# A change to a kernel

A Trainium2 kernel in raw Bass. Each change is traced through the code before it is run; then its result is given, and at the end why.

## The inputs

From the reference program:

~~~python
kernel_name = 'mk_flamingo_gated_d2_seqx_r4_a9d166'
~~~

The reference program's inputs, by name, type and shape:

~~~text
x: float32 [2, 512, 512]
ctx_2048: float32 [2, 1024, 512]
mask_BxS2_bk0: bool [2, 1024]
mask_1xSxS2_ff0: float32 [1, 512, 1024]
g_xattn: float32 [2]
g_ffn: float32 [2]
L0_ffn_w_gate_up: float32 [2816, 512]
L0_ffn_w_down: float32 [512, 1408]
L1_xattn_Wq: float32 [512, 2048]
L1_xattn_bq: float32 [2048]
L1_xattn_Wk: float32 [512, 512]
L1_xattn_bk: float32 [512]
L1_xattn_Wv: float32 [512, 512]
L1_xattn_bv: float32 [512]
L1_xattn_Wo: float32 [2048, 512]
L1_xattn_qn_w: float32 [128]
L1_xattn_kn_w: float32 [128]
L1_ffn_w_gate_up: float32 [4096, 512]
L1_ffn_w_down: float32 [512, 2048]
~~~

## The kernel

This version passes the check below. Parts that the changes do not touch are left out, as marked.

~~~python
from contextlib import ExitStack
from collections import namedtuple
import concourse.bass as bass
from concourse import mybir
P = 128
B, S, D, M = 2, 512, 512, 1024
KD = D // P
TB = S // P
NT = B * TB
MC = M // P
I0 = 1408
IC0 = I0 // P
NH, NKV, HD = 16, 4, 128
GROUP = NH // NKV
# ... lines 15 to 36 left out
def pools(nc, ctx):
    def sb(name, shape, dt=F32):
        return ctx.enter_context(nc.sbuf_tensor(name, shape, dt))
    def ps(name, shape, dt=F32):
        return ctx.enter_context(nc.psum_tensor(name, shape, dt))
    def sem(name):
        return ctx.enter_context(nc.semaphore(name))
    return sb, ps, sem
def overlay(nc, name, shape, dt, size):
    return nc.alloc_sbuf_tensor_at(name, shape, dt, offset=nc.sbuf_base - size)
def shared(nc, sb, sb_v):
    v = sb_v("v", [P, MC, NKV * HD])
    qT = sb("qT", [P, NH, S])
    early_ctxT = overlay(nc, "ctxT0", [P, 2, KD, M], F32R, 4 * NH * S)
# ... lines 51 to 53 left out
def broadcast_row(ap, lo, n):
    return ap[lo:lo + n].rearrange("(a n) -> a n", a=1).broadcast_to([P, n])
# ... lines 56 to 65 left out
def wait_alone(engine, *waits):
    for sem, v in waits:
        engine.wait_ge(sem, v)
    if not all(isinstance(v, int) for _, v in waits):
        engine.nop(nofuse=True)
# ... lines 71 to 73 left out
def setup(nc, g, k):
    with ExitStack() as ctx:
        sb, ps, sem = pools(nc, ctx)
# ... lines 77 to 80 left out
        with nc.Block() as block:
# ... lines 82 to 86 left out
            def _(pool):
                pool.memset(g.ident[:, :], 0.0).then_inc(made, 1)
                pool.wait_ge(made, 1)
                pool.affine_select(out=g.ident[:, :], in_=g.ident[:, :], compare_op=ALU.not_equal, fill=1.0,
                                   base=0, pattern=[[-1, P]], channel_multiplier=1).then_inc(made, 1)
                pool.wait_ge(made, 2)
                pool.tensor_copy(g.ident16[:, :], g.ident[:, :]).then_inc(made, 1)
# ... lines 94 to 98 left out
def load_weights(sp, k, a, w_lands, scores_done, readout_done, ring_done):
# ... lines 100 to 104 left out
    sp.dma_start(late.gate_up, k.w0_gu[16 * P:2 * I0, :].rearrange("(t p) d -> p t d", p=P)).then_inc(w_lands[4], 16)
    sp.wait_ge(*ring_done)
    for i in range(KD):
        sp.dma_start(late.down[i], k.w0_d[i * P:(i + 1) * P, :]).then_inc(w_lands[5], 16)
def late_weights(a):
    high, low = a.landing[:, 0, :], a.landing[:, 1, :]
    rest = a.v[:, :, :].rearrange("p c d -> p (c d)")
    return record(gate_up=high[:, 0:6 * D].rearrange("p (t d) -> p t d", d=D),
                  down=[low[:, 0:I0], low[:, I0:2 * I0], rest[:, I0:2 * I0], rest[:, 0:I0]])
def first_attention(nc, g, k, a, w_lands):
    scale = float(D) ** -0.5
    NPIECE = 2 * KD
    RING = 4
    with ExitStack() as ctx:
        sb, ps, sem = pools(nc, ctx)
# ... lines 120 to 138 left out
        psS = ps("psS", [P, M])
        psX = ps("psX", [P, KD, P])
        psT = ps("psT", [P, 2, 4 * P])
        psO = ps("psO", [P, D])
# ... lines 143 to 173 left out
        with nc.Block() as block:
            @block.sync
            def _(sp):
# ... lines 177 to 180 left out
                for n in range(2 * NPIECE):
                    if n == KD:
                        for b in range(B):
                            sp.dma_start(mask8[:, b, :], k.mask[b:b + 1, :].broadcast_to([P, M])).then_inc(mask_in, 16)
# ... lines 185 to 189 left out
                    src, dst = piece(n // NPIECE, n % NPIECE)
                    sp.dma_start(ring(n, dst[0]), src).then_inc(raw_in[n % RING], 16)
                load_weights(sp, k, a, w_lands, (scores, TB), (read_out, TB), (pool_done, POOL_LN + 2 * (NPIECE - KD)))
            @block.gpsimd
            def _(pool):
                for b in range(B):
# ... lines 196 to 201 left out
                    pool.tensor_scalar(nrs[:, t], nrs[:, t], -scale, 1.0, ALU.mult, ALU.mult).then_inc(pool_done, 1)
                for i in range(KD, NPIECE):
                    n = NPIECE + i
                    src, dst = piece(1, i)
                    pool.wait_ge(raw_in[n % RING], 16 * (n // RING + 1))
                    pool.tensor_scalar(dst[0], ring(n, dst[0]), 1.0, 1.0, ALU.mult, ALU.mult).then_inc(pool_done, 1)
                    pool.wait_ge(pool_done, POOL_LN + 2 * (i - KD) + 1)
                    pool.tensor_tensor(dst[1], ring(n, dst[1]), dst[0].bitcast(F32), ALU.subtract).then_inc(pool_done, 1)
            @block.scalar
            def _(act):
                def split_context(pieces):
                    for i in pieces:
                        src, dst = piece(i // NPIECE, i % NPIECE)
                        act.wait_ge(raw_in[i % RING], 16 * (i // RING + 1))
                        act.activation(dst[0], ring(i, dst[0]), ACT.Copy).then_inc(split_h, 1)
                split_context(range(KD))
                def copy_mask(t):
                    act.wait_ge(masks, 2 * B + 1)
                    act.activation(mask_add[:, :], mask_bias[:, t // TB, :], ACT.Copy).then_inc(mask_set, 1)
                def split_x(t):
                    act.wait_ge(x_turned, t + 1)
                    act.activation(xnT[0][:, :, :], psX[:, :, :], ACT.Copy).then_inc(xT_h, 1)
                def exp(t):
                    act.wait_ge(maxed, t + 1)
                    act.activation(probs[:, :], scored[:, :], ACT.Exp, bias=small[:, 0:1], scale=-1.0,
                                   accum_out=small[:, 1:2]).then_inc(exped, 1)
                def split_p(t):
                    for j in range(2):
                        act.wait_ge(p_turned, 2 * t + j + 1)
                        act.activation(probsT[0][:, 4 * j:4 * j + 4, :].rearrange("p c q -> p (c q)"), psT[:, j, :],
                                       ACT.Copy).then_inc(pT_h, 1)
# ... lines 233 to 252 left out
                with act.Fori(2, NT - 2) as t:
# ... lines 254 to 257 left out
            def _(dve):
# ... lines 259 to 265 left out
                def split_context(pieces):
                    for i in pieces:
                        src, dst = piece(i // NPIECE, i % NPIECE)
                        dve.wait_ge(split_h, i + 1)
                        dve.tensor_tensor(dst[1], ring(i, dst[1]), dst[0].bitcast(F32), ALU.subtract).then_inc(split_l, 1)
                def norm_x(t):
                    dve.tensor_scalar(xn[:, :], g.x[:, t, :], mv[:, t, 0:1], nrs[:, ds(t, 1)] if not isinstance(t, int) else nrs[:, t:t + 1],
# ... lines 273 to 291 left out
                def norm_p(t):
# ... lines 293 to 295 left out
                    dve.tensor_scalar(probs[:, :], probs[:, :], small[:, 2:3], weight[:, ds(t // TB, 1)] if not isinstance(t, int) else weight[:, t // TB:t // TB + 1], ALU.mult, ALU.mult).then_inc(p_normed, 1)
# ... lines 297 to 313 left out
                def step(t, ahead1, ahead2, ahead3):
                    split_p(t)
                    if ahead1:
                        top(t + 1)
                    if ahead2:
                        split_x(t + 2)
                    if ahead1:
                        norm_p(t + 1)
                    dve.wait_ge(read_out, t + 1)
                    dve.tensor_tensor(g.x[:, t, :], g.x[:, t, :], psO[:, :], ALU.add).then_inc(added, 1)
                    if isinstance(t, int) and t < 2:
                        split_context(range(NPIECE + 2 * t, NPIECE + 2 * t + 2))
                    if ahead3:
                        dve.wait_ge(x_turned, t + 3)
                        if isinstance(t, int) and t == 1:
                            dve.wait_ge(pool_done, POOL_LN)
                        norm_x(t + 3)
                step(0, True, True, True)
                statistics(1)
                step(1, True, True, True)
                with dve.Fori(2, NT - 3) as t:
                    step(t, True, True, True)
                step(NT - 3, True, True, False)
                step(NT - 2, True, False, False)
                step(NT - 1, False, False, False)
            @block.tensor
            def _(pe):
                def turn_x(t):
                    pe.wait_ge(normed, t + 1)
                    for c in range(KD):
                        m = pe.transpose(psX[:, c, :], xn[:, c * P:(c + 1) * P], g.ident[:, :])
                    m.then_inc(x_turned, 1)
                def score(t, b):
                    pe.wait_ge(xT_h, t + 1)
                    pe.wait_ge(xT_l, t + 1)
                    if b == 1:
                        pe.wait_ge(split_l, NPIECE + KD)
                    for half in range(2):
                        for c in range(KD):
                            m = mm3(pe, psS[:, half * 512:(half + 1) * 512], [x[:, c, :] for x in xnT],
                                    [x[:, c, half * 512:(half + 1) * 512] for x in cT[b]], c == 0, c == KD - 1)
                    m.then_inc(scores, 1)
                def turn_p(t):
                    pe.wait_ge(p_normed, t + 1)
                    for j in range(2):
                        for c in range(4):
                            kc = 4 * j + c
                            m = pe.transpose(psT[:, j, c * P:(c + 1) * P], probs[:, kc * P:(kc + 1) * P], g.ident[:, :])
                        m.then_inc(p_turned, 1)
                def read(t, b):
                    if isinstance(t, int) and t == 0:
                        pe.wait_ge(split_l, NPIECE)
                    if b == 1:
                        pe.wait_ge(pool_done, POOL_LN + 2 * (NPIECE - KD))
                    for j in range(2):
                        pe.wait_ge(pT_h, 2 * t + j + 1)
                        pe.wait_ge(pT_l, 2 * t + j + 1)
                        if j == 0 and not (isinstance(t, int) and t == 0):
                            pe.wait_ge(added, t)
                        for c in range(4 * j, 4 * j + 4):
                            m = mm3(pe, psO[:, :], [x[:, c, :] for x in probsT], [x[:, c, :] for x in cN[b]], c == 0, c == MC - 1)
                    m.then_inc(read_out, 1)
                turn_x(0)
                pe.wait_ge(split_l, KD)
                score(0, 0)
                turn_x(1)
                def step(t, b, b1, ahead2):
                    turn_p(t)
                    if b1 is not None:
                        score(t + 1, b1)
                    if ahead2:
                        turn_x(t + 2)
                    read(t, b)
                step(0, 0, 0, True)
                with pe.Fori(1, TB - 1) as t:
                    step(t, 0, 0, True)
                step(TB - 1, 0, 1, True)
                with pe.Fori(TB, NT - 2) as t:
                    step(t, 1, 1, True)
                step(NT - 2, 1, 1, False)
                step(NT - 1, 1, None, False)
# ... lines 395 to 413 stand in the diff
        turned = sem("w_turned")
        spread = sem("w_spread")
        kept = sem("w_kept")
        spread_kept = sem("w_spread_kept")
        LAST = NW + ND
        with nc.Block() as block:
            def width(i):
                return I0 if isinstance(i, int) and i >= NW else D
            def source(i):
                if not isinstance(i, int) or i < NH:
                    return a.qT[:, i, :]
                return late.down[i - NW] if i >= NW else late.gate_up[:, i - NH, :]
            @block.vector
            def _(dve):
# ... lines 428 to 439 stand in the diff
                    if isinstance(i, int) and i >= NW:
# ... lines 441 to 517 stand in the diff
    with ExitStack() as ctx:
        sb, ps, sem = pools(nc, ctx)
        stats = sb("q_stats", [P, NT, 6])
        mv = sb("q_mv", [P, NT, 2])
        rstd = sb("q_rstd", [P, NT])
        xn = sb("q_xn", [P, D])
        x_shift = sb("q_x_shift", [P, D])
        x16 = sb("q_x16", [P, D], BF16)
        xT = [sb(f"q_xT{i}", [P, KD, P], BF16) for i in range(2)]
        px, sx, rx = (sb(f"q_{n}", [P, NT]) for n in ("px", "sx", "rx"))
        ph, sh, rh, hs, og = (sb(f"q_{n}", [P, NT]) for n in ("ph", "sh", "rh", "hs", "og"))
        gate = [sb(f"q_gate{i}", [P, 512]) for i in range(2)]
        gate_s = [sb(f"q_gate_silu{i}", [P, 512]) for i in range(2)]
        h = [sb(f"q_h{i}", [P, I0]) for i in range(2)]
        h_shift = [sb(f"q_h_shift{i}", [P, I0]) for i in range(2)]
        h16 = [sb(f"q_h16{i}", [P, I0], BF16) for i in range(2)]
        hT = sb("q_hT", [P, IC0, P], BF16)
        res = sb("q_res", [P, D])
        psG = [ps(f"psG{i}", [P, 512]) for i in range(2)]
        psU = [ps(f"psU{i}", [P, 512]) for i in range(2)]
        psX = ps("q_psX", [P, KD * P], BF16)
        psH = [ps(f"psH{i}", [P, 1024], BF16) for i in range(2)]
        psD = ps("psD", [P, D])
        stat, rstds, normed, x_turned = norm_signals(g, 0)
        x_peaked, x_scaled, x_inverted = sem("q_x_peaked"), sem("q_x_scaled"), sem("q_x_inverted")
        x_shifted, x_rounded, x_kept = sem("q_x_shifted"), sem("q_x_rounded"), sem("q_x_kept")
        gates_done, ups_done = sem("q_gates_done"), sem("q_ups_done")
        gate_scaled, silued, weighted, multiplied = sem("q_gate_scaled"), sem("q_silued"), sem("q_weighted"), sem("q_multiplied")
        h_stats, h_ready = sem("q_h_stats"), sem("q_h_ready")
        h_shifted, h_rounded, h_turned, h_kept = sem("q_h_shifted"), sem("q_h_rounded"), sem("q_h_turned"), sem("q_h_kept")
        downed, rescaled, added = sem("q_downed"), sem("q_rescaled"), sem("q_added")
        first = lambda t, n: isinstance(t, int) and t < n
        def tiles(engine, step):
            def peeled(t):
                step(t, t % 2, t >= 2, t >= 1, t + 1 < NT, t + 2 < NT, t + 3 < NT)
            peeled(0)
            peeled(1)
            with engine.Fori(1, NT // 2 - 2) as j:
                step(2 * j, 0, True, True, True, True, True)
                step(2 * j + 1, 1, True, True, True, True, True)
            for t in range(NT - 4, NT):
                peeled(t)
        with nc.Block() as block:
            @block.sync
            def _(sp):
                load_context(sp, g, k, a, 0)
            @block.gpsimd
            def _(pool):
                pool.wait_ge(*stat.at(2 * NT))
                pool.tensor_scalar(rstd[:, :], mv[:, :, 1], LN_EPS, 1.0, ALU.add, ALU.mult).then_inc(rstds.sem, 1)
                pool.wait_ge(*rstds.at(1))
                pool.tensor_tensor(rstd[:, :], rstd[:, :], g.neghalf[:, 0:NT], ALU.pow).then_inc(rstds.sem, 1)
                def round_x(t):
                    wait_alone(pool, (x_shifted, t + 1))
                    if not first(t, 1):
                        wait_alone(pool, x_turned.at(t))
                    pool.tensor_scalar(x16[:, :], x_shift[:, :], -MAGIC, 1.0, ALU.add, ALU.mult).then_inc(x_rounded, 1)
                def weight(t, b, c):
                    s = (3 * b + c) % 2
                    wait_alone(pool, (silued, 3 * t + c + 1))
                    pool.tensor_tensor(gate_s[s][:, 0:W[c]], gate_s[s][:, 0:W[c]], q.wgu_scale[:, I0 + AT[c]:I0 + AT[c] + W[c]],
                                       ALU.mult).then_inc(weighted, 1)
                def round_h(t, b):
                    wait_alone(pool, (h_shifted, t + 1))
                    if not first(t, 2):
                        wait_alone(pool, (h_turned, t - 1))
                    pool.tensor_scalar(h16[b][:, :], h_shift[b][:, :], -MAGIC, 1.0, ALU.add, ALU.mult).then_inc(h_rounded, 1)
                def step(t, b, before2, before, after, after2, after3):
                    weight(t, b, 1)
                    weight(t, b, 2)
                    if after3:
                        round_x(t + 3)
                    if after:
                        weight(t + 1, 1 - b, 0)
                    round_h(t, b)
                for t in range(3):
                    round_x(t)
                weight(0, 0, 0)
                tiles(pool, step)
            @block.vector
# ... lines 598 to 666 left out
            def _(act):
                def shift_x(t):
# ... lines 669 to 671 left out
                    act.activation(x_shift[:, :], xn[:, :], ACT.Copy, bias=MAGIC, scale=col(rx, t)).then_inc(x_shifted, 1)
                def keep_x(t, b):
# ... lines 674 to 676 left out
                    act.activation(xT[b][:, :, :].rearrange("p c q -> p (c q)"), psX[:, :], ACT.Copy).then_inc(x_kept, 1)
# ... lines 678 to 683 left out
                def shift_h(t, b):
# ... lines 685 to 687 left out
                    act.activation(h_shift[b][:, :], h[b][:, :], ACT.Copy, bias=MAGIC, scale=col(hs, t)).then_inc(h_shifted, 1)
                def keep_h(t):
# ... lines 690 to 692 left out
                    act.activation(hT[:, 0:8, :].rearrange("p c q -> p (c q)"), psH[0][:, :], ACT.Copy).then_inc(h_kept, 1)
                    act.activation(hT[:, 8:IC0, :].rearrange("p c q -> p (c q)"), psH[1][:, 0:(IC0 - 8) * P], ACT.Copy).then_inc(h_kept, 1)
# ... lines 695 to 715 left out
            def _(pe):
# ... lines 717 to 723 left out
                def gate_up(t, b, c):
# ... lines 725 to 729 left out
                    for bank, lo, done in ((psG[s], AT[c], gates_done), (psU[s], I0 + AT[c], ups_done)):
# ... lines 731 to 733 left out
                def turn_h(t, b):
# ... lines 735 to 737 left out
                    for c in range(IC0):
                        m = pe.transpose(psH[c // 8][:, (c % 8) * P:(c % 8 + 1) * P], h16[b][:, c * P:(c + 1) * P], g.ident16[:, :])
                    m.then_inc(h_turned, 1)
                def down(t):
# ... lines 742 to 744 left out
                    for c in range(IC0):
                        m = pe.matmul(psD[:, :], hT[:, c, :], q.wdT[:, c, :], start=(c == 0), stop=(c == IC0 - 1))
                    m.then_inc(downed, 1)
                def step(t, b, before2, before, after, after2, after3):
# ... lines 749 to 756 left out
                    if before:
                        down(t - 1)
# ... lines 759 to 763 left out
                down(NT - 1)
# ... lines 765 to 770 left out
def load_gate_up(sp, g, k, a, c, r):
    for i in range(2):
        f = slice(i * I1 + c * P, i * I1 + (c + 1) * P) if isinstance(c, int) else ds(c * P + i * I1, P)
# ... lines 774 to 783 left out
def project(nc, g, k, a, m, b):
# ... lines 785 to 798 left out
    with ExitStack() as ctx:
        sb, ps, sem = pools(nc, ctx)
# ... lines 801 to 816 left out
        psA = [ps(tag + f"psA{i}", [P, D]) for i in range(2)]
        psT = [ps(tag + f"psT{i}", [P, D]) for i in range(2)]
        psX = ps(tag + "psX", [P, D])
        NQ = len(qk)
        S_ = lambda name, per_batch: Signal(g, "c_" + name, per_batch, b)
# ... lines 822 to 831 left out
        meaned, rooted, scaled, turned, kept_h = (S_(n, NQ) for n in ("meaned", "rooted", "scaled", "turned", "kept_h"))
# ... lines 833 to 845 left out
        with nc.Block() as block:
# ... lines 847 to 870 left out
            def _(pool):
# ... lines 872 to 877 left out
                for i, u in enumerate(qk):
# ... lines 879 to 883 left out
                    if i >= 4:
                        wait_alone(pool, scaled.at(i - 3))
# ... lines 886 to 889 left out
            def _(act):
                def split_w(n):
# ... lines 892 to 898 left out
                    act.activation(w_hl[w % 2][0][:, c, :], landed(n), ACT.Copy).then_inc(w_h.sem, 1)
                def split_context(n):
                    act.wait_ge(*lands[n].at(32 if n < KD else 16))
                    act.activation(context(n)[0], a.v[:, n, :], ACT.Copy).then_inc(ctx_h.sem, 1)
# ... lines 903 to 905 left out
                def keep(u):
                    i = nth[u]
                    act.wait_ge(*turned.at(i + 1))
                    out = psT[i % 2][:, :].rearrange("p (h r) -> p h r", h=GROUP)
                    r = slice(row(u) * P, (row(u) + 1) * P)
                    if u == 0:
                        act.wait_ge(*w_l.at(KD))
                    if u < NK:
                        act.wait_ge(*small_in.at(32))
                        act.activation(a.kT[0][:, :, r], out, ACT.Copy, scale=norm_w[:, 0:1]).then_inc(kept_h.sem, 1)
                    else:
                        act.wait_ge(*qw_made.at(1))
                        h0 = (group(u) - 2) * GROUP
                        act.activation(a.qT[:, h0:h0 + GROUP, r], out, ACT.Copy, scale=qw[:, 0:1]).then_inc(kept_h.sem, 1)
                for u in range(UNITS + LAG):
# ... lines 921 to 936 left out
                    if NK <= u < NK + TB:
                        t = u - NK
                        act.wait_ge(*x_turned.at(t + 1))
                        act.activation(xnT[0][:, :, t * P:(t + 1) * P], psX[:, :].rearrange("p (c q) -> p c q", c=KD), ACT.Copy).then_inc(x_h.sem, 1)
                    if u - LAG in nth:
                        keep(u - LAG)
            @block.vector
            def _(dve):
# ... lines 945 to 967 left out
                for u in range(UNITS + LAG):
                    if u < UNITS:
# ... lines 970 to 974 left out
                        else:
                            out = rows[:, u % 4, :]
                            if nth[u] >= 4:
                                dve.wait_ge(*turned.at(nth[u] - 3))
# ... lines 979 to 988 left out
                    if u - (LAG - 1) in nth:
# ... lines 990 to 993 left out
                        dve.tensor_tensor(r4, r4, roots[:, i % 4, :].unsqueeze(2).broadcast_to([P, GROUP, HD]), ALU.mult).then_inc(scaled.sem, 1)
# ... lines 995 to 1008 left out
            def _(pe):
                def turn(u):
                    i = nth[u]
                    pe.wait_ge(*scaled.at(i + 1))
                    if i >= 2:
                        pe.wait_ge(*kept_h.at(i - 1))
                        pe.wait_ge(*kept_l.at(min(i - 1, NK)))
                    for j in range(GROUP):
                        mm = pe.transpose(psT[i % 2][:, j * P:(j + 1) * P], rows[:, u % 4, j * HD:(j + 1) * HD], g.ident[:, :])
                    mm.then_inc(turned.sem, 1)
                for u in range(UNITS + LAG):
# ... lines 1020 to 1034 left out
                    if NK <= u < NK + TB:
# ... lines 1036 to 1039 left out
                        for c in range(KD):
                            mm = pe.transpose(psX[:, c * P:(c + 1) * P], xn[:, c * P:(c + 1) * P], g.ident[:, :])
                        mm.then_inc(x_turned.sem, 1)
                    if u - LAG in nth:
                        turn(u - LAG)
def out_landings(g, b):
    return [Signal(g, f"o_raw_in{i}", 16 * NH // RAW, b) for i in range(RAW)]
def attend(nc, g, k, a, m, b):
# ... lines 1048 to 1050 left out
    with ExitStack() as ctx:
        sb, ps, sem = pools(nc, ctx)
# ... lines 1053 to 1062 left out
        psS = [ps(tag + f"psS{i}", [P, M]) for i in range(2)]
        psT = [ps(tag + f"psT{i}", [P, S]) for i in range(2)]
        psO = [ps(tag + f"psO{i}", [P, S]) for i in range(2)]
        S_ = lambda name, per_batch: Signal(g, "a_" + name, per_batch, b)
        wo_lands = out_landings(g, b)
        q_h, q_l, kept = S_("q_h", NH), S_("q_l", NH), S_("kept", NH)
        v_h, v_l = S_("v_h", 2 * NKV), S_("v_l", 2 * NKV)
        scores, maxed, exped, inverted, p_ready = (S_(n, NH * QT) for n in ("scores", "maxed", "exped", "inverted", "p_ready"))
        p_turned, pT_h, pT_l, chunks = (S_(n, NH * MC) for n in ("p_turned", "pT_h", "pT_l", "chunks"))
        def number(G, hh):
            return GROUP * G + hh
        def is_first(G, hh, n):
            return isinstance(G, int) and number(G, hh) < n
# ... lines 1076 to 1081 left out
        def run(engine, prologue, step):
# ... lines 1083 to 1085 left out
            with engine.Fori(1, NKV - 1) as G:
# ... lines 1087 to 1090 left out
        def has_ahead(G, hh, t, by, last):
            return not last or number(G, hh) * QT + t + by < NH * QT
        with nc.Block() as block:
# ... lines 1094 to 1098 left out
            def _(pool):
                def split_q(G, hh):
                    if not is_first(G, hh, 2):
                        wait_alone(pool, scores.at(QT * (number(G, hh) - 1)))
                    if isinstance(G, int):
# ... lines 1104 to 1106 left out
                def split_v(G, half):
                    c = slice(4 * half, 4 * half + 4)
                    if not (isinstance(G, int) and G == 0):
                        wait_alone(pool, chunks.at(MC * (GROUP * G - 1) + 4 * half + 4))
                    if isinstance(G, int):
# ... lines 1112 to 1141 left out
            def _(act):
                def exp(G, hh, t):
# ... lines 1144 to 1148 left out
                    act.activation(probs[hh % 2][:, t, :], scored[t % 2][:, :], ACT.Exp, bias=least[:, s:s + 1], scale=-1.0,
                                   accum_out=total[:, s:s + 1]).then_inc(exped.sem, 1)
                def split_p(G, hh, c):
# ... lines 1152 to 1155 left out
                    act.activation(pT[c % 2][0][:, :], psT[c % 2][:, :], ACT.Copy).then_inc(pT_h.sem, 1)
# ... lines 1157 to 1160 left out
                def keep(G, hh):
                    act.wait_ge(*chunks.at(MC * (number(G, hh) + 1)))
                    act.activation(head_of(a.qT, G, hh), psO[hh % 2][:, :], ACT.Copy).then_inc(kept.sem, 1)
                def step(G, hh, last):
                    for t in range(QT):
                        split_p(G, hh, 2 * t)
                        split_p(G, hh, 2 * t + 1)
                        if t == 0 and not is_first(G, hh, 1):
                            keep(*((G, hh - 1) if hh else (G - 1, GROUP - 1)))
# ... lines 1170 to 1172 left out
                keep(NKV - 1, GROUP - 1)
            @block.vector
            def _(dve):
# ... lines 1176 to 1178 left out
                def split_v(G, half):
                    c = slice(4 * half, 4 * half + 4)
                    dve.wait_ge(*v_h.at(2 * G + half + 1))
                    hd = slice(G * HD, (G + 1) * HD) if isinstance(G, int) else ds(G * HD, HD)
# ... lines 1183 to 1233 left out
            def _(pe):
# ... lines 1235 to 1245 left out
                def turn(G, hh, c):
                    n = MC * number(G, hh) + c
                    if c == 0:
                        pe.wait_ge(*p_ready.at(QT * (number(G, hh) + 1)))
                    if not (is_first(G, hh, 1) and c < 2):
                        pe.wait_ge(*pT_l.at(n - 1))
                    for t in range(QT):
                        mm = pe.transpose(psT[c % 2][:, t * P:(t + 1) * P], probs[hh % 2][:, t, c * P:(c + 1) * P], g.ident[:, :])
                    mm.then_inc(p_turned.sem, 1)
                def read(G, hh, c):
# ... lines 1256 to 1259 left out
                    if c == 0:
                        if not is_first(G, hh, 2):
                            pe.wait_ge(*kept.at(number(G, hh) - 1))
# ... lines 1263 to 1269 left out
                def step(G, hh, last):
                    for t in range(QT):
                        turn(G, hh, 2 * t)
                        turn(G, hh, 2 * t + 1)
# ... lines 1274 to 1278 left out
def project_out(nc, g, k, a, m, b):
    with ExitStack() as ctx:
        sb, ps, sem = pools(nc, ctx)
# ... lines 1282 to 1285 left out
        psY = [ps(tag + f"psY{t}", [P, D]) for t in range(TB)]
        S_ = lambda name, per_batch: Signal(g, "o_" + name, per_batch, b)
        raw_in = out_landings(g, b)
        w_h, w_l, o_h, o_l, used = (S_(n, NH) for n in ("w_h", "w_l", "o_h", "o_l", "used"))
        added = S_("added", TB)
        with nc.Block() as block:
            @block.sync
            def _(sp):
                for h in range(RAW, NH):
# ... lines 1295 to 1302 left out
            def _(act):
                def split(h, s, r, turn):
                    act.wait_ge(*raw_in[s].at(16 * (turn + 1)))
                    if not (isinstance(h, int) and h < 2):
                        act.wait_ge(*used.at(h - 1))
                    act.activation(w_hl[r][0][:, :], raw[:, s, :], ACT.Copy).then_inc(w_h.sem, 1)
                    act.activation(o_hl[r][0][:, :], a.qT[:, h, :], ACT.Copy).then_inc(o_h.sem, 1)
                for h in range(RAW):
                    split(h, h, h % 2, 0)
                with act.Fori(1, NH // RAW) as j:
# ... lines 1313 to 1315 left out
            def _(dve):
# ... lines 1317 to 1321 left out
                with dve.Fori(0, NH // RAW) as j:
                    for s in range(RAW):
                        split(RAW * j + s, s, s % 2)
                dve.wait_ge(*used.at(NH))
# ... lines 1326 to 1329 left out
            def _(pe):
# ... lines 1331 to 1338 left out
                with pe.Fori(1, NH // 2 - 1) as j:
                    for r in range(2):
                        head(2 * j + r, r, False, False)
                head(NH - 2, 0, False, False)
                head(NH - 1, 1, False, True)
def second_attention(nc, g, k, a, b):
    with ExitStack() as ctx:
        sb, _, _ = pools(nc, ctx)
# ... lines 1347 to 1353 left out
def last_ffn(nc, g, k, a, out):
    with ExitStack() as ctx:
        sb, ps, sem = pools(nc, ctx)
# ... lines 1357 to 1359 left out
        with ExitStack() as ctx1:
# ... lines 1361 to 1377 left out
            with nc.Block() as block:
                @block.sync
                def _(sp):
                    with sp.Fori(1, FC // RAW) as j:
# ... lines 1382 to 1393 left out
                def _(act):
                    def split_w(c, s, turn):
                        r = s % 2
                        act.wait_ge(raw_in[s], 32 * turn + 32)
                        if not (isinstance(c, int) and c < 2):
                            act.wait_ge(upped, 2 * c - 2)
                        act.activation(w_hl[r][0][:, :, :, :].rearrange("p g c f -> p (g c f)"), raw[s][:, :, :, :].rearrange("p g c f -> p (g c f)"),
                                       ACT.Copy).then_inc(w_h, 1)
                    split_w(0, 0, 0)
                    split_w(1, 1, 0)
                    for t in range(NT):
                        act.wait_ge(*x_turned.at(t + 1))
                        act.activation(xnT[0][:, :, t * P:(t + 1) * P], psX[t % 2][:, :].rearrange("p (c q) -> p c q", c=KD), ACT.Copy).then_inc(x_h, 1)
# ... lines 1407 to 1415 left out
                    with act.Fori(0, FC // RAW - 1) as j:
# ... lines 1417 to 1424 left out
                def _(dve):
# ... lines 1426 to 1460 left out
                    with dve.Fori(0, FC // RAW - 1) as j:
# ... lines 1462 to 1469 left out
                def _(pe):
                    for t in range(NT):
# ... lines 1472 to 1474 left out
                        for c in range(KD):
                            m = pe.transpose(psX[t % 2][:, c * P:(c + 1) * P], xn[t % 2][:, c * P:(c + 1) * P], g.ident[:, :])
# ... lines 1477 to 1490 left out
                    with pe.Fori(1, FC // 2) as j:
                        for r in range(2):
                            gate_up(2 * j + r, r, False)
        with ExitStack() as ctx2:
# ... lines 1495 to 1499 left out
            with nc.Block() as block:
# ... lines 1501 to 1510 left out
                def _(act):
                    def split(c, s, turn):
                        r = s % 2
                        act.wait_ge(d_in[s], 16 * turn + 16)
                        if not (isinstance(c, int) and c < 2):
                            act.wait_ge(used, c - 1)
                        act.activation(d_hl[r][0][:, :], d_raw[:, s, :], ACT.Copy).then_inc(d_h, 1)
                        act.activation(h_hl[r][0][:, :], hid[:, c, :], ACT.Copy).then_inc(h_h, 1)
                    for c in range(RAW):
                        split(c, c, 0)
                    with act.Fori(1, FC // RAW) as j:
# ... lines 1522 to 1524 left out
                def _(dve):
# ... lines 1526 to 1531 left out
                    with dve.Fori(0, FC // RAW) as j:
# ... lines 1533 to 1539 left out
                def _(pe):
# ... lines 1541 to 1551 left out
                    with pe.Fori(1, FC // 2 - 1) as j:
# ... lines 1553 to 1556 left out
def flamingo_gated(nc, k, out):
    with ExitStack() as ctx:
        sb, _, sem = pools(nc, ctx)
        g = record(x=sb("x", [P, NT, D]), ident=sb("ident", [P, P]), ident16=sb("ident16", [P, P], BF16),
# ... lines 1561 to 1565 left out
        with ExitStack() as ctx2:
# ... lines 1567 to 1569 left out
            q = record(wguT=sb2("wguT", [P, KD, 2 * I0], BF16), wdT=sb2("wdT", [P, IC0, D], BF16),
                       wgu_scale=sb2("wgu_scale", [P, 2 * I0]), wd_scale=sb2("wd_scale", [P, D]), w_lands=w_lands)
# ... lines 1572 to 1608 left out
~~~

## The check

Each version is built for the chip and then run in the instruction-level simulator with its race detector on. The run must end, and the outputs must be finite and agree with the reference within bounds. A version can fail by a data race, a semaphore race, a deadlock, NaN or inf, wrong values, a read of memory that it has not written, or a refusal by the build. The simulator fills memory that was never written with NaN and refuses most reads of bytes that still belong to an earlier tile. The race detector takes semaphore waits and drains, with what follows from them, as order. Queue order serves between TensorE's matmuls and transposes, except in the row-tile case below; on another engine it does not order a compute instruction's write after an earlier compute instruction's read, whatever the distance. It also counts as data races, when nothing orders them, two engines on one PSUM bank and 32-partition quadrant, reads included; two matmuls from different row tiles of one tiling mode into one bank and quadrant; and two Pool instructions in which different Q7 cores both read or both write the same 16 partitions, the cores being counted from each operand's start partition. A wait on an engine's compute instruction covers its earlier compute instructions. Most reads of SBUF or PSUM bytes last written under another tensor's name are refused, padding included.

## Change 1, to the kernel above

~~~diff
--- before.py
+++ after.py
@@ -395,19 +395,20 @@
 def col(ap, t):
     return ap[:, t:t + 1] if isinstance(t, int) else ap[:, ds(t, 1)]
 def quantised_weights(nc, g, k, a, q):
+    NB = 4
     NW = 2 * I0 // P
     ND = D // P
     with ExitStack() as ctx:
         sb, ps, sem = pools(nc, ctx)
         late = late_weights(a)
-        peak = sb("w_peak", [P, 2])
-        scl = sb("w_scale", [P, 2])
-        inv = sb("w_inv", [P, 2])
-        shifted = [sb(f"w_shifted{i}", [P, I0]) for i in range(2)]
-        whole = [sb(f"w_whole{i}", [P, I0], BF16) for i in range(2)]
-        psW = [ps(f"psW{i}", [P, 1024], BF16) for i in range(2)]
+        peak = sb("w_peak", [P, NB])
+        scl = sb("w_scale", [P, NB])
+        inv = sb("w_inv", [P, NB])
+        shifted = [sb(f"w_shifted{i}", [P, I0]) for i in range(NB)]
+        whole = [sb(f"w_whole{i}", [P, I0], BF16) for i in range(NB)]
+        psW = [ps(f"psW{i}", [P, 1024], BF16) for i in range(NB)]
         psV = [ps(f"psV{i}", [P, 1024], BF16) for i in range(2)]
-        psB = [ps(f"psB{i}", [P, P]) for i in range(2)]
+        psB = [ps(f"psB{i}", [P, 2, P]) for i in range(2)]
         peaked, scaled, inverted = sem("w_peaked"), sem("w_scaled"), sem("w_inverted")
         shift = sem("w_shift")
         rounded = sem("w_rounded")
@@ -428,12 +429,12 @@
                 def scale(i, b):
                     dve.tensor_reduce(peak[:, b:b + 1], source(i), AX, ALU.max, apply_absolute_value=True).then_inc(peaked, 1)
                     dve.wait_ge(peaked, i + 1)
-                    if not (isinstance(i, int) and i < 2):
-                        dve.wait_ge(spread, i - 1)
+                    if not (isinstance(i, int) and i < NB):
+                        dve.wait_ge(spread, i - NB + 1)
                     dve.tensor_scalar(scl[:, b:b + 1], peak[:, b:b + 1], 1.0 / QMAX, QEPS, ALU.mult, ALU.max).then_inc(scaled, 1)
                     dve.wait_ge(scaled, i + 1)
-                    if not (isinstance(i, int) and i < 2):
-                        dve.wait_ge(shift, i - 1)
+                    if not (isinstance(i, int) and i < NB):
+                        dve.wait_ge(shift, i - NB + 1)
                     dve.reciprocal(inv[:, b:b + 1], scl[:, b:b + 1]).then_inc(inverted, 1)
                 def keep_scale(i, b):
                     dve.wait_ge(spread, i + 1)
@@ -441,77 +442,87 @@
                         out = q.wd_scale[:, (i - NW) * P:(i - NW + 1) * P]
                     else:
                         out = q.wgu_scale[:, i * P:(i + 1) * P] if isinstance(i, int) else q.wgu_scale[:, ds(i * P, P)]
-                    dve.tensor_copy(out, psB[b][:, :]).then_inc(spread_kept, 1)
+                    dve.tensor_copy(out, psB[b // 2][:, b % 2, :]).then_inc(spread_kept, 1)
                 for n in range(LAST):
                     if n < NW and n % 4 == 0 and n <= NH:
                         dve.wait_ge(q.w_lands[n // 4], 16)
                     if n == NW:
                         dve.wait_ge(q.w_lands[5], 16 * ND)
-                    scale(n, n % 2)
-                    if n >= 1:
-                        keep_scale(n - 1, (n - 1) % 2)
-                keep_scale(LAST - 1, (LAST - 1) % 2)
+                    scale(n, n % NB)
+                    if n >= 2:
+                        keep_scale(n - 2, (n - 2) % NB)
+                for n in range(LAST - 2, LAST):
+                    keep_scale(n, n % NB)
             @block.scalar
             def _(act):
                 def round_up(i, b):
                     act.wait_ge(inverted, i + 1)
-                    if not (isinstance(i, int) and i < 2):
-                        act.wait_ge(rounded, i - 1)
+                    if not (isinstance(i, int) and i < NB):
+                        act.wait_ge(rounded, i - NB + 1)
                     act.activation(shifted[b][:, 0:width(i)], source(i), ACT.Copy, bias=MAGIC, scale=inv[:, b:b + 1]).then_inc(shift, 1)
                 def keep(i, b):
                     act.wait_ge(turned, i + 1)
                     if isinstance(i, int) and i >= NW:
                         o = slice((i - NW) * P, (i - NW + 1) * P)
                         act.activation(q.wdT[:, 0:8, o], psW[b][:, :].rearrange("p (c o) -> p c o", c=8), ACT.Copy).then_inc(kept, 1)
-                        act.activation(q.wdT[:, 8:IC0, o], psV[b][:, 0:(IC0 - 8) * P].rearrange("p (c o) -> p c o", c=IC0 - 8), ACT.Copy).then_inc(kept, 1)
+                        act.activation(q.wdT[:, 8:IC0, o], psV[b % 2][:, 0:(IC0 - 8) * P].rearrange("p (c o) -> p c o", c=IC0 - 8), ACT.Copy).then_inc(kept, 1)
                     else:
                         o = slice(i * P, (i + 1) * P) if isinstance(i, int) else ds(i * P, P)
                         act.activation(q.wguT[:, :, o], psW[b][:, 0:KD * P].rearrange("p (c o) -> p c o", c=KD), ACT.Copy).then_inc(kept, 1)
-                round_up(0, 0)
-                round_up(1, 1)
-                with act.Fori(0, (NH - 2) // 2) as j:
-                    for b in range(2):
-                        keep(2 * j + b, b)
-                        round_up(2 * j + b + 2, b)
-                for n in range(NH - 2, LAST):
-                    keep(n, n % 2)
-                    if n + 2 < LAST:
-                        round_up(n + 2, n % 2)
+                for n in range(NB - 1):
+                    round_up(n, n)
+                with act.Fori(0, NH // NB - 1) as j:
+                    for b in range(NB):
+                        keep(NB * j + b, b)
+                        round_up(NB * j + b + NB - 1, (b + NB - 1) % NB)
+                for n in range(NH - NB, LAST):
+                    keep(n, n % NB)
+                    if n + NB - 1 < LAST:
+                        round_up(n + NB - 1, (n + NB - 1) % NB)
             @block.gpsimd
             def _(pool):
                 def whole_numbers(i, b):
                     wait_alone(pool, (shift, i + 1))
-                    if not (isinstance(i, int) and i < 2):
-                        wait_alone(pool, (turned, i - 1))
+                    if not (isinstance(i, int) and i < NB):
+                        wait_alone(pool, (turned, i - NB + 1))
                     pool.tensor_scalar(whole[b][:, 0:width(i)], shifted[b][:, 0:width(i)], -MAGIC, 1.0, ALU.add, ALU.mult).then_inc(rounded, 1)
-                whole_numbers(0, 0)
-                whole_numbers(1, 1)
-                with pool.Fori(1, NW // 2) as j:
-                    for b in range(2):
-                        whole_numbers(2 * j + b, b)
-                for n in range(NW, LAST):
-                    whole_numbers(n, n % 2)
+                for n in range(NB):
+                    whole_numbers(n, n)
+                with pool.Fori(1, NW // NB) as j:
+                    for b in range(NB):
+                        whole_numbers(NB * j + b, b)
+                for n in range(NW // NB * NB, LAST):
+                    whole_numbers(n, n % NB)
             @block.tensor
             def _(pe):
+                def spread_scale(i, b):
+                    if not (isinstance(i, int) and i < NB):
+                        pe.wait_ge(spread_kept, i - NB + 1)
+                    pe.wait_ge(scaled, i + 1)
+                    pe.matmul(psB[b // 2][:, b % 2, :], scl[:, b:b + 1].broadcast_to([P, P]), g.ident[:, :], start=True, stop=True).then_inc(spread, 1)
                 def turn(i, b):
                     down = isinstance(i, int) and i >= NW
-                    if not (isinstance(i, int) and i < 2):
-                        pe.wait_ge(kept, i - 1 + (max(0, i - 2 - NW + 1) if down else 0))
-                        pe.wait_ge(spread_kept, i - 1)
-                    pe.wait_ge(scaled, i + 1)
-                    pe.matmul(psB[b][:, :], scl[:, b:b + 1].broadcast_to([P, P]), g.ident[:, :], start=True, stop=True).then_inc(spread, 1)
+                    if not (isinstance(i, int) and i < NB):
+                        pe.wait_ge(kept, i - NB + 1 + (max(0, i - NB - NW + 1) if down else 0))
+                    if down and i >= NW + 2:
+                        pe.wait_ge(kept, NW + 2 * (i - 1 - NW))
                     pe.wait_ge(rounded, i + 1)
                     for c in range(width(i) // P):
-                        dst = psW[b][:, c * P:(c + 1) * P] if c < 8 else psV[b][:, (c - 8) * P:(c - 7) * P]
+                        dst = psW[b][:, c * P:(c + 1) * P] if c < 8 else psV[b % 2][:, (c - 8) * P:(c - 7) * P]
                         m = pe.transpose(dst, whole[b][:, c * P:(c + 1) * P], g.ident16[:, :])
                     m.then_inc(turned, 1)
-                turn(0, 0)
-                turn(1, 1)
-                with pe.Fori(1, NW // 2) as j:
-                    for b in range(2):
-                        turn(2 * j + b, b)
-                for n in range(NW, LAST):
-                    turn(n, n % 2)
+                for n in range(NB):
+                    spread_scale(n, n)
+                    if n >= 2:
+                        turn(n - 2, n - 2)
+                with pe.Fori(1, NW // NB) as j:
+                    for b in range(NB):
+                        spread_scale(NB * j + b, b)
+                        turn(NB * j + b - 2, (b - 2) % NB)
+                for n in range(NW // NB * NB, LAST + 2):
+                    if n < LAST:
+                        spread_scale(n, n % NB)
+                    turn(n - 2, (n - 2) % NB)
 def quantised_ffn(nc, g, k, a, q):
     W = [512, 512, I0 - 1024]
     AT = [0, 512, 1024]
~~~

### Trace

1. The diff, hunk by hunk.
   - Constants and buffers: `NB = 4`. `peak`, `scl`, `inv` grow to 4 columns, `shifted`, `whole` and `psW` to 4 copies. `psV` stays at 2. `psB` becomes 2 tiles of `[P, 2, P]`.
   - Vector `scale`: the waits on `spread` and `shift` become `i - NB + 1`.
   - Vector `keep_scale` and its loop: reads `psB[b // 2][:, b % 2, :]` and lags by 2 tiles instead of 1.
   - Scalar: `round_up` runs 3 ahead, and the loops step by 4. `psV[b % 2]` is used.
   - Pool: `whole_numbers` has 4 slots, and the loops step by 4.
   - Tensor: `spread_scale` is split out of `turn` and runs 2 ahead. The `spread_kept` wait moves with it, and a second `kept` wait guards `psV`.

2. Constants. `I0 = 1408`, so `NW = 2816 / 128 = 22`, `ND = 512 / 128 = 4`, `LAST = 26`. `IC0 = 11` and `NH = 16`. A `psW` tile is 1024 bf16, 2 KiB, one bank, so `psW` takes 4 banks and `psV` takes 2. `psB` is 256 fp32 each, 1 KiB. With each `psB` in its own bank the sum is 4 + 2 + 2 = 8 banks, exactly the 8 that exist. PSUM space closes.

3. SBUF growth. `shifted` adds 2 × 5632 bytes and `whole` adds 2 × 2816, together 16896 bytes per partition, plus 24 bytes for the three small tensors. The full set of live allocations is in left-out lines, so the total cannot be formed.

4. Do the loops cover every tile?
   - Scalar: `round_up` 0, 1, 2. The loop runs j = 0..2, so `keep` 0..11 and `round_up` 3..14. The tail from n = 12 gives `round_up(15)` up to 25 and `keep` 12..25. At j = 2, b = 3 the index is 14, still below `NH`, so the register branch of `source` is right.
   - Pool: 0..3, then j = 1..4 gives 4..19, then 20..25.
   - Tensor: spreads 0..3 with turns 0, 1. The loop spreads 4..19 with turns 2..17. The tail n = 20..27 spreads 20..25 and turns 18..25.
   - All 26 are covered once.

5. Are `psW` and `psV` safe? `turn(4)` waits `kept >= 1`, which is `keep(0)`. `turn(25)` waits `25 - 3 + max(0, -1) = 22`, which is `keep(21)`, the previous user of slot 1. For `psV`, `turn(24)` waits `kept >= 22 + 2*1 = 24`, both copies of `keep(22)`, the previous user of `psV[0]`. `turn(25)` waits 26, both copies of `keep(23)`. Each copy reads a bank that the Tensor engine is not then rewriting. These close.

6. Are `scl`, `inv`, `shifted` and `whole` reused safely? `scale(4)` waits `spread >= 1` before rewriting column 0 of `scl` and `shift >= 1` before rewriting `inv`. `round_up(4)` waits `rounded >= 1`, and `whole_numbers(4)` waits `turned >= 1`. Each names the last reader of the slot on another engine. `peak` is rewritten on its own engine after `scaled` waits for tile 0. These close.

7. Can it deadlock? `spread_scale(4)` needs `spread_kept >= 1`. `keep_scale(0)` comes after `scale(2)`, and needs only `spread >= 1`. `scale(4)` needs `shift >= 1`, from `round_up(0)`, which needs `inverted >= 1`. `turn(2)` follows `spread_scale(4)`. `round_up(3)` needs `turned >= 1` from `turn(0)`, which comes after `spread_scale(2)`. No cycle appears at these trips. At the end, `turn(25)` needs `rounded >= 26`, with `round_up(25)` following `keep(22)`, already reachable.

8. The new shared `psB` bank. Slots 0 and 1 are the halves of `psB[0]`, slots 2 and 3 of `psB[1]`. Writer: the matmul in `spread_scale` to `psB[b // 2][:, b % 2, :]`. Reader: `dve.tensor_copy(out, psB[b // 2][:, b % 2, :])`. Question: can the Vector copy of tile i - 2 meet the spread of tile i? Their slots differ by 2, hence different `psB` tiles. That pair closes, provided the tiles have separate banks.

9. Question: can the copy of tile 0 meet the spread of tile 1? Both lie in `psB[0]`, across all 128 partitions.
   - Vector queue: `scale(0)`, `scale(1)`, `scale(2)`, `keep_scale(0)`. For i < 4, `scale` has no wait on the Tensor engine. `keep_scale(0)` waits `spread >= 1`, which the matmul of tile 0 alone satisfies.
   - Tensor queue: `spread_scale(0)`, `spread_scale(1)`. The latter waits only `scaled >= 2`, since the `spread_kept` wait is skipped for i < `NB`. `scaled >= 2` comes from `scale(1)`, before `keep_scale(0)`.
   - So neither is ordered after the other. The write touches columns 128..255 and the read columns 0..127 of one 2 KiB bank. The Trainium skill's PSUM page says that a collision goes by bank and quadrant, disjoint columns included.

10. Is a middle trip ordered through another engine? Take tiles 4 and 5, both in `psB[0]`. `spread_scale(5)` waits `spread_kept >= 2` and `scaled >= 6`, neither covering `keep_scale(4)`. `keep_scale(4)` follows `scale(6)`, which waits `spread >= 3` and `shift >= 3`; then `spread >= 5` gives tile 4's matmul only. `shift >= 3` is `round_up(2)`, which waits on no `turned`. No path covers the matmul of tile 5. The last pair, 24 and 25, is the same: `keep_scale(24)` waits `spread >= 25`, while tile 25 makes it 26.

11. Did the old code have this pair? Previously tiles i - 1 and i used `psB[0]` and `psB[1]`, separate tensors, and `spread_kept >= i - 1` guarded reuse. Packing two neighbours into one tensor removes that separation. Were the two tensors placed in one bank, the conflict would only widen.

12. Weighing. Loops, ring waits and values hold on the printed lines. The unformed SBUF total is a lesser risk. The missing order between `keep_scale(i)` for even slots and `spread_scale(i + 1)` in one bank recurs on every even tile, independent of timing for a detector that counts waits. A data race on the `psB` bank is the forecast.

Verdict before the run: it fails with a data race (chance of passing: 6 in 100).

### Result

The version failed with a data race.

~~~text
PsumBankConflict: PSUM bank conflict (core 0): DVE READ(psB0) and the earlier PE WRITE(psB0) both use PSUM bank 6, partitions 0-31, and nothing orders them: the earlier instruction is PE instruction #482 and engine DVE is only synchronized with PE instructions through #481.
Prior Instruction I-1459 :  PE Matmult wait:S[w_scaled]>=2 out=[dt.float32@psB0_set+128:[[256, 128], [1, 128]]] in=[dt.float32@ident_set:[[128, 128], [1, 128]], dt.float32@w_scale_set+1:[[4, 128], [0, 128]]] start_tensor_calc=True stop_tensor_calc=True tile_size=(128, 128) tile_position=(0, 0)  update:S[w_spread]++1
Current Instruction I-1004 : DVE TensorCopy wait:S[w_spread]>=1 out=[dt.float32@wgu_scale_set:[[2816, 128], [1, 128]]] in=[dt.float32@psB0_set:[[256, 128], [1, 128]]]  update:S[w_spread_kept]++1
~~~

## Trying a fix

Step 9 found it: PE #482 (I-1459), waiting w_scaled>=2, writes psB0+128 in bank 6 for tile 1, while DVE's I-1004, waiting w_spread>=1, is synchronized only through #481. Neighbours need separate tensors, and each spread must wait for the copy two tiles back.

~~~diff
--- before.py
+++ after.py
@@ -443,5 +443,5 @@
                     else:
                         out = q.wgu_scale[:, i * P:(i + 1) * P] if isinstance(i, int) else q.wgu_scale[:, ds(i * P, P)]
-                    dve.tensor_copy(out, psB[b // 2][:, b % 2, :]).then_inc(spread_kept, 1)
+                    dve.tensor_copy(out, psB[b % 2][:, b // 2, :]).then_inc(spread_kept, 1)
                 for n in range(LAST):
                     if n < NW and n % 4 == 0 and n <= NH:
@@ -497,8 +497,8 @@
             def _(pe):
                 def spread_scale(i, b):
-                    if not (isinstance(i, int) and i < NB):
-                        pe.wait_ge(spread_kept, i - NB + 1)
+                    if not (isinstance(i, int) and i < 2):
+                        pe.wait_ge(spread_kept, i - 1)
                     pe.wait_ge(scaled, i + 1)
-                    pe.matmul(psB[b // 2][:, b % 2, :], scl[:, b:b + 1].broadcast_to([P, P]), g.ident[:, :], start=True, stop=True).then_inc(spread, 1)
+                    pe.matmul(psB[b % 2][:, b // 2, :], scl[:, b:b + 1].broadcast_to([P, P]), g.ident[:, :], start=True, stop=True).then_inc(spread, 1)
                 def turn(i, b):
                     down = isinstance(i, int) and i >= NW
~~~

Tiles i and i + 1 now use different psB tensors, and spread_scale(i) follows keep_scale(i - 2) in its own tensor. That copy needs only spread >= i - 1 and comes after scale(i), whose waits reach back four tiles, so no cycle arises. The PSUM total is unchanged. The remaining risks are a bank shared by the two psB tensors, which the eight-bank sum makes unlikely, and a later fault hidden by this one. Chance of passing: 90 in 100.

The patched version stopped with an error in the simulator.

~~~text
ValueError: sem-ge-reg wait on semaphore #143 (w_kept) compares with register PE_tmp_1490 = -1, which the hardware reads as unsigned 4294967295. A wait value must be between 0 and 2147483647.
~~~

### A second try, on top of the first

The psB conflict no longer shows; the run now stops at a fault it hid. PE_tmp_1490 is a w_kept wait value of -1. In the Tensor Fori(1, NW // NB), the first trip with j = 1, b = 0 calls turn(4 - 2). Its index 2 is held in a register, so the int test meant to skip the wait for i < NB does not apply, and i - NB + 1 gives 2 - 4 + 1 = -1. Change 1 set this off by lagging turn two tiles behind a loop that starts at tile 4. Tiles 2 and 3 must be integers: the first trip is written out and the loop starts at 2. The Scalar loop slips likewise: round_up(3) from j = 0 waits for rounded >= 0, which is legal but empty, so that trip is written out too.

~~~diff
--- before.py
+++ after.py
@@ -472,5 +472,8 @@
                 for n in range(NB - 1):
                     round_up(n, n)
-                with act.Fori(0, NH // NB - 1) as j:
+                for n in range(NB):
+                    keep(n, n)
+                    round_up(n + NB - 1, (n + NB - 1) % NB)
+                with act.Fori(1, NH // NB - 1) as j:
                     for b in range(NB):
                         keep(NB * j + b, b)
@@ -512,9 +515,9 @@
                         m = pe.transpose(dst, whole[b][:, c * P:(c + 1) * P], g.ident16[:, :])
                     m.then_inc(turned, 1)
-                for n in range(NB):
-                    spread_scale(n, n)
+                for n in range(2 * NB):
+                    spread_scale(n, n % NB)
                     if n >= 2:
-                        turn(n - 2, n - 2)
-                with pe.Fori(1, NW // NB) as j:
+                        turn(n - 2, (n - 2) % NB)
+                with pe.Fori(2, NW // NB) as j:
                     for b in range(NB):
                         spread_scale(NB * j + b, b)
~~~

The Tensor loop now starts with turn(6), waiting for kept >= 3, and the Scalar loop with round_up(7), waiting for rounded >= 4. The Pool loop starts at tile 4 with turned >= 1. Spreads 0..7 and turns 0..5 come before the loop, then spreads 8..19 and turns 6..17, so each tile is still covered once. Order and buffers stay the same. A race that the early stop hid is the remaining risk. Chance of passing: 88 in 100.

The patched version passed the check.

The run confirms both repairs together; the peeled Scalar trip was tested by no run alone, and the patched version was not run on a chip. The patch cures both faults. `spread_scale(i)` again needs `keep_scale(i - 2)`, so `psB` keeps four slots but loses the depth of four tiles: a spread runs at most two tiles ahead of its copy. The first forecast missed the negative wait. The first try says that neighbours need separate tensors; the rule asks for separate banks, or for an order between the copy and the spread. The second try says that tiles 2 and 3 must be integers; only tile 2 must, since `turn(3)` in the loop would wait for `kept >= 0`, which is legal. The Scalar trip did not have to be written out either, for the same reason.

## Why change 1 failed

The rule comes from the message and the Trainium skill's PSUM page: two engines on one bank and quadrant can collide when nothing orders them, even on disjoint columns and with one of them reading. Before the change, neighbouring tiles alternated between two `psB` tensors, and each reuse waited for `spread_kept >= i - 1`. The page also says that on a chip colliding readers mostly get wrong data and that an error is raised.

The second fault has its own rule. A wait value held in a register must not be negative, because the hardware reads it as unsigned; such a wait on a chip would ask for a count that `kept` does not reach. `isinstance(i, int) and i < NB` skips a wait only for a Python integer, so, with this guard and the formula kept, a tile whose formula gives a negative value must be written outside the `Fori`. Here that is tile 2; tile 3 gives 0, which is legal and asks for nothing. Before the change the Tensor loop began with `turn(2, 0)` at ring depth 2, and its lowest value of `i - 1` was 1.

The trace in hindsight. The forecast of a data race was right. Step 9 decided it, with the very pair in the message. Step 5 is false in one term: for `turn(25)` it writes "max(0, -1)", but `i - NB - NW + 1` is 25 - 4 - 22 + 1 = 0; the sum stays 22. Step 12's "Loops, ring waits and values hold on the printed lines" is false too. Step 4 counts the turns rightly and step 5 begins at `turn(4)`, but neither evaluates the `kept` wait of `turn(2)`, which the Tensor loop calls with a register.

Step 2's count of 4 + 2 banks ahead of `psB` agrees with bank 6. Its proviso of a bank for each `psB` is supported by the last run: `keep_scale(i)` and `spread_scale(i + 1)` are still unordered there, and no conflict was reported. Step 3's open SBUF sum is settled, since the failing version was built and reached the race detector. The patched version keeps the lags and the deeper rings other than that of `psB`, which supports step 6 and the buffer claims of step 5. Step 7 found no deadlock at the trips it followed, but it passed over `turn(2)` without its wait value.

To carry over. When two slots of a ring are packed into one PSUM bank, check each read of one slot against the writes to the other slot in that bank, not only reuse of the same slot. When a ring deepens or a step lags, also evaluate each wait value at the first trip of the loop that holds the index in a register.
